# A change to a kernel

A Trainium2 kernel in raw Bass for eight cores. Each change is traced through the code before it is run; then its result is given, and at the end why.

## The inputs

From the reference program:

~~~python
kernel_name = 'mk_xattn_seq_d2_seqx_r8_3f70e7'
~~~

The reference program's inputs, by name, type and shape, before any split over the cores:

~~~text
x: float32 [32, 64, 256]
ctx_1024: float32 [32, 64, 128]
pos_1xS: int32 [1, 64]
mask_BxS_ik0: int32 [32, 64]
L0_xattn_W_mem: float32 [256, 128]
L0_xattn_W_gate: float32 [256, 512]
L0_xattn_b_gate: float32 [256]
L0_xattn_norm_w: float32 [256]
L1_xattn_ln_in_w: float32 [256]
L1_xattn_ln_post_attn_w: float32 [256]
L1_xattn_ln_post_cross_w: float32 [256]
L1_xattn_v_qkv: float32 [256, 768]
L1_xattn_l_qkv: float32 [256, 768]
L1_xattn_v_dense: float32 [256, 256]
L1_xattn_l_dense: float32 [256, 256]
L1_xattn_cq_w: float32 [256, 128]
L1_xattn_ckv_w: float32 [128, 256]
L1_xattn_cdense_w: float32 [128, 256]
L1_xattn_v_gate: float32 [256, 688]
L1_xattn_v_up: float32 [256, 688]
L1_xattn_v_down: float32 [688, 256]
L1_xattn_l_gate: float32 [256, 688]
L1_xattn_l_up: float32 [256, 688]
L1_xattn_l_down: float32 [688, 256]
~~~

## The kernel

This version passes the check below. Parts that the changes do not touch are left out, as marked.

~~~python
from contextlib import ExitStack
import concourse.bass as bass
from concourse import mybir
F32 = mybir.dt.float32
F32R = mybir.dt.float32r
I32 = mybir.dt.int32
ALU = mybir.AluOpType
ACT = mybir.ActivationFunctionType
AX_X = mybir.AxisListType.X
P = 128
B, S, D, C = 32, 64, 256, 128
CORES = 8
TOK = B * S // CORES
NT = TOK // P
KD = D // P
E = 2
HEADS = 16
HD, CHD = D // HEADS, C // HEADS
PAIRS = HEADS // 2
INNER = 688
FULL = INNER // P
LEFT = INNER - FULL * P
UNITS = FULL + 1
WIDE = 2 * P
PARTS = tuple(min(WIDE, INNER - at) for at in range(0, INNER, WIDE))
EPS = 1e-6
MASKED = -1e30
VB, CVB = 2 * HD + 2, 2 * CHD + 2
GU = 2 * INNER
QKV = 3 * D
STAGE = 8 * P
RING = 5
EPS_COL = D
AT_LN = P + S + 8
AT_TRIG = AT_LN + 3 * KD
AT_POS = AT_TRIG + 2 * HD
AT_MASK = AT_POS + S
FIXED = 5 * S
def build_program(nc, a, out):
    with ExitStack() as ctx:
        def sb(name, shape, dt=F32):
            return ctx.enter_context(nc.sbuf_tensor(name, shape, dt))
        def sem(name):
            return ctx.enter_context(nc.semaphore(name))
        def sems(name, n):
            return [sem(f"{name}{k}") for k in range(n)]
        qkv_hi, qkv_lo = sb("qkv_hi", [P, KD, E, QKV], F32R), sb("qkv_lo", [P, KD, E, QKV], F32R)
        gu_hi, gu_lo = sb("gu_hi", [P, KD * E * GU], F32R), sb("gu_lo", [P, KD * E * GU], F32R)
        down_hi, down_lo = sb("down_hi", [P, UNITS, E * D], F32R), sb("down_lo", [P, UNITS, E * D], F32R)
        stage = sb("stage", [P, RING, STAGE])
        w_late = sb("w_late", [P, 2 * C + KD * C + 2 * D])
        fixed = sb("fixed", [P, FIXED])
        dense_hi, dense_lo = sb("dense_hi", [P, KD, E * D], F32R), sb("dense_lo", [P, KD, E * D], F32R)
        with (nc.sbuf_tensor("xw", [P, KD * C + KD * TOK + TOK], F32) as xw,
              nc.sbuf_tensor("w_gate_x", [P, KD * D], F32) as w_gate_x,
              nc.sbuf_tensor("w_l0", [P, 2 * C + KD * D + 2 * D], F32) as w_l0,
              nc.sbuf_tensor("q0", [P, TOK], F32) as q0,
              nc.sbuf_tensor("p0", [P, 2, P], F32) as p0,
              nc.sbuf_tensor("am", [P, TOK], F32) as am,
              nc.sbuf_tensor("b_hi", [1, D], F32R) as b_hi,
              nc.sbuf_tensor("b_lo", [1, D], F32R) as b_lo,
              nc.sbuf_tensor("norm0", [P, D], F32) as norm0):
            pass
        h = sb("h", [P, NT, INNER])
        h_hi, h_lo = sb("h_hi", [P, UNITS, TOK], F32R), sb("h_lo", [P, UNITS, TOK], F32R)
        t_hi, t_lo = sb("t_hi", [P, KD, E, TOK], F32R), sb("t_lo", [P, KD, E, TOK], F32R)
        f = sb("f", [P, NT, D + 1])
        res = sb("res", [P, NT, D + 1])
        sm = sb("sm", [P, NT, 2, 512])
        v_tok = sb("v_tok", [P, NT, D])
        q_t = sb("q_t", [P, NT, 2, P])
        kblk = sb("kblk", [P, NT, 2, 2, P])
        vblk = sb("vblk", [P, NT, 2, PAIRS, VB])
        ckblk = sb("ckblk", [P, 4, TOK])
        cvblk = sb("cvblk", [P, NT, 2, PAIRS, CVB])
        ctx_n = sb("ctx_n", [P, NT, D])
        ctx_hi, ctx_lo = sb("ctx_hi", [P, NT, KD, P], F32R), sb("ctx_lo", [P, NT, KD, P], F32R)
        mi_hi, mi_lo = sb("mi_hi", [P, NT, D], F32R), sb("mi_lo", [P, NT, D], F32R)
        x2_t = sb("x2_t", [P, NT, KD, P])
        cq_t = sb("cq_t", [P, NT, P])
        cctx_n = sb("cctx_n", [P, NT, C])
        cctx_t = sb("cctx_t", [P, NT, P])
        y = sb("y", [P, NT, D])
        diag = sb("diag", [P, NT, E, P], F32R)
        ident, causal, consts = fixed[:, 0:P], fixed[:, P:P + S], fixed[:, P + S:P + S + 8]
        ln = fixed[:, AT_LN:AT_LN + 3 * KD].rearrange("p (n k) -> p n k", n=3)
        trig_tab = fixed[0:S, AT_TRIG:AT_TRIG + 2 * HD]
        pos_i = fixed[0:S, AT_POS:AT_POS + S].bitcast(I32)
        mask_in = fixed[:, AT_MASK:AT_MASK + 2 * NT].bitcast(I32).rearrange("p (n t) -> p n t", n=2)
        ident_r, minus_r, causal_r = sb("ident_r", [P, P], F32R), sb("minus_r", [P, P], F32R), sb("causal_r", [P, S], F32R)
        qkv_scale = sb("qkv_scale", [P, KD])
        b_row = sb("b_row", [1, D])
        ones_row = sb("ones_row", [1, P], F32R)
        mask_is1, pick, pick_half = sb("mask_is1", [P, 2, NT]), sb("pick", [P, E, NT]), sb("pick_half", [P, E, NT])
        pos_f, pos_neg = sb("pos_f", [S, S]), sb("pos_neg", [S, S])
        onehot = sb("onehot", [S, 2, S])
        trig, trig_s = sb("trig", [P, 2, HD]), sb("trig_s", [P, NT, 2, HD])
        top0, sum0 = sb("top0", [P, NT]), sb("sum0", [P, 2, NT])
        top = sb("top", [P, NT, 2, 8], F32R)
        inv = sb("inv", [P, NT, PAIRS, 2])
        mean_sq, rms = sb("mean_sq", [P, 4, NT]), sb("rms", [P, 4, NT])
        both, minus_half = sb("both", [P, NT]), sb("minus_half", [P, 1])
        idle = sb("idle", [P, 2 * P], F32R)
        ps = ctx.enter_context(nc.psum_tensor("ps", [P, 8, 512], F32))
        at_c = KD * C + KD * TOK
        w_mem, x_t = xw[:, 0:KD * C], xw[:, KD * C:at_c].rearrange("p (k n) -> p k n", k=KD)
        c_t, c_tok = xw[:, at_c:], w_l0[:, 0:2 * C].rearrange("p (b c) -> p b c", b=2)
        at_ctx = 2 * C + KD * D
        w_gate_m = w_l0[:, 2 * C:at_ctx]
        w_ctx = w_l0[:, at_ctx:]
        at_cq, at_cdense = 2 * C, 2 * C + KD * C
        w_ckv, w_cq = w_late[:, 0:2 * C], w_late[:, at_cq:at_cdense]
        w_cdense, ln_mlp = w_late[:, at_cdense:at_cdense + D], w_late[:, at_cdense + D:]
        def SC(t, c):
            return 4 * t + c
        def G(t):
            return 4 * t + 2
        def H(t):
            return 4 * t + 3
        def strip_bank(t, j):
            return (SC(t, 0), SC(t, 1), G(t), H(t))[j]
        def half_banks(t, c):
            return ps[:, strip_bank(t, 2 * c):strip_bank(t, 2 * c) + 2, 0:2 * P]
        def part_bank(t, j):
            return (SC(t, 0), SC(t, 1), G(t))[j]
        def turned_bank(t, j):
            return (H(t), SC(t, 0), SC(t, 1))[j]
        GM, TRIG, XT, Q0 = SC(0, 1), SC(0, 1), SC(1, 1), H(1)
        CK, CV = SC(0, 0), SC(0, 1)
        def tile(t):
            return slice(t * P, (t + 1) * P)
        def inner(n):
            return slice(0, P if n < FULL else LEFT)
        def blocks_of(j):
            return range(2 * j, 2 * j + (2 if j < len(PARTS) - 1 else UNITS - 2 * j))
        def gu_part(w, j, k, e):
            width = 2 * PARTS[j]
            at = KD * E * 2 * WIDE * j + (k * E + e) * width
            return w[:, at:at + width]
        chunks = [(a["w_qkv"][k, e], P, QKV, qkv_hi[:, k, e], qkv_lo[:, k, e]) for k in range(KD) for e in range(E)]
        DENSE_CHUNK = len(chunks)
        chunks += [(a["w_dense"], P, KD * E * D, dense_hi[:, :, :].rearrange("p k n -> p (k n)"),
                    dense_lo[:, :, :].rearrange("p k n -> p (k n)"))]
        GU_CHUNK = len(chunks)
        for j, width in enumerate(PARTS):
          for k in range(KD):
            at = KD * E * 2 * WIDE * j + k * E * 2 * width
            cols = slice(at, at + E * 2 * width)
            chunks.append((a["w_gu"][:, cols], P, cols.stop - cols.start, gu_hi[:, cols], gu_lo[:, cols]))
        DOWN_CHUNK = len(chunks)
        dh, dl = (w[:, 0:FULL].rearrange("p n c -> p (n c)") for w in (down_hi, down_lo))
        for n in range(0, FULL, 2):
            cols = slice(n * E * D, min(n + 2, FULL) * E * D)
            chunks.append((a["w_down"][:, cols], P, cols.stop - cols.start, dh[:, cols], dl[:, cols]))
        chunks.append((a["w_down_left"], LEFT, E * D, down_hi[0:LEFT, FULL], down_lo[0:LEFT, FULL]))
        def turn(n):
            return n // RING + 1
        def h_part(t, j):
            return h[:, t, j * WIDE:j * WIDE + PARTS[j]]
        def part_count(t, j):
            return t * len(PARTS) + j + 1
        def turned_parts(t, j):
            bank = ps[:, turned_bank(t, j), 0:2 * P].rearrange("p (n c) -> p n c", c=P)
            n = 2 * j
            if j < len(PARTS) - 1:
                return [(h_hi[:, n:n + 2, tile(t)], h_lo[:, n:n + 2, tile(t)], bank)]
            return [(h_hi[:, n, tile(t)], h_lo[:, n, tile(t)], bank[:, 0]),
                    (h_hi[0:LEFT, n + 1, tile(t)], h_lo[0:LEFT, n + 1, tile(t)], bank[0:LEFT, 1])]
        def down_chunk(n):
            return DOWN_CHUNK + (n // 2 if n < FULL else (FULL + 1) // 2)
        xw_in, fixed_in, gate_m_in, c_tok_in, gate_x_in, b_in, norm_in, late_in = (
            sem(n) for n in "xw_in fixed_in gate_m_in c_tok_in gate_x_in b_in norm_in late_in".split())
        stored = sem("stored")
        raw_in, w_hi_r, w_lo_r = (sems(n, RING) for n in "raw_in w_hi_r w_lo_r".split())
        zeroed, filled, scale_r, cq_w_r = sem("zeroed"), sem("filled"), sem("scale_r"), sem("cq_w_r")
        pos_done, trig_mm, trig_r, gm_mm, gm_r = (sem(n) for n in "pos_done trig_mm trig_r gm_mm gm_r".split())
        mask_set, is1, pick_v, picks, half_r, diag_r = (
            sem(n) for n in "mask_set is1 pick_v picks half_r diag_r".split())
        ck_mm, ck_r, cv_r = sem("ck_mm"), sem("ck_r"), sem("cv_r")
        idle_set, b_hi_r, b_lo_r = sem("idle_set"), sem("b_hi_r"), sem("b_lo_r")
        q0_mm, q0_r, sc0_mm, top0_r, low0_r, exp0_r, sum0_r, inv0_r, p0_r = (
            sem(n) for n in "q0_mm q0_r sc0_mm top0_r low0_r exp0_r sum0_r inv0_r p0_r".split())
        p0t_mm, p0t_r, am_mm, am_r, mcz_mm, tanh_r, gated, fused, g_r, xt_mm = (
            sem(n) for n in "p0t_mm p0t_r am_mm am_r mcz_mm tanh_r gated fused g_r xt_mm".split())
        sq_r, vsum_r, rms_r, x1_r = sems("sq_r", 4), sem("vsum_r"), sems("rms_r", 4), sem("x1_r")
        ft_mm, ft_hi, ft_lo, qk_mm, v_mm, v_r, vb_r = (
            sem(n) for n in "ft_mm ft_hi ft_lo qk_mm v_mm v_r vb_r".split())
        trigs_r, rope_parts, q_rope, k_rope, qt_mm, kt_mm, qt_r, kb_r = (
            sem(n) for n in "trigs_r rope_parts q_rope k_rope qt_mm kt_mm qt_r kb_r".split())
        s_mm, top_r, low_r, exp_r, pt_mm, pt_r = (sems(n, 2) for n in "s_mm top_r low_r exp_r pt_mm pt_r".split())
        pv_mm, inv_r, ctx_r = sems("pv_mm", 2), sems("inv_r", 2), sems("ctx_r", 2)
        ctxt_mm, ctx_hi_r, ctx_lo_r, dense_mm, x2_v, x2_r = (
            sem(n) for n in "ctxt_mm ctx_hi_r ctx_lo_r dense_mm x2_v x2_r".split())
        x2t_mm, x2t_r, cq_mm, cq_r = sem("x2t_mm"), sem("x2t_r"), sem("cq_mm"), sem("cq_r")
        cctxt_mm, cctxt_r, cd_mm, x3_r = sem("cctxt_mm"), sem("cctxt_r"), sem("cd_mm"), sem("x3_r")
        mi_r, mi_hi_r, mi_lo_r, mit_hi_mm, mit_lo_mm, mit_hi_r, mit_lo_r = (
            sem(n) for n in "mi_r mi_hi_r mi_lo_r mit_hi_mm mit_lo_mm mit_hi_r mit_lo_r".split())
        gu_mm, ht_mm, th_r, tg_r, h_r, h_hi_r, h_lo_r, down_mm, y_v, y_r = (
            sem(n) for n in "gu_mm ht_mm th_r tg_r h_r h_hi_r h_lo_r down_mm y_v y_r".split())
        def f32(ap):
            return ap.bitcast(F32)
        block = ctx.enter_context(nc.Block())
        @block.sync
        def _(sp):
            def load_chunk(n):
                src, rows, cols = chunks[n][:3]
                if n >= RING:
                    sp.wait_ge(w_lo_r[n % RING], turn(n - RING))
                sp.dma_start(stage[0:rows, n % RING, 0:cols], src).then_inc(raw_in[n % RING], 16)
            sp.dma_start(xw[:, :], a["xw"]).then_inc(xw_in, 16)
            sp.dma_start(fixed[:, :], a["fixed"]).then_inc(fixed_in, 16)
            sp.dma_start(w_l0[:, 2 * C:at_ctx + D], a["w_gate_m"]).then_inc(gate_m_in, 16)
            sp.dma_start(w_l0[:, 0:2 * C], a["c_tok"]).then_inc(c_tok_in, 16)
            sp.dma_start(w_gate_x[:, :], a["w_gate_x"]).then_inc(gate_x_in, 16)
            sp.dma_start(b_row[:, :], a["b_gate"]).then_inc(b_in, 16)
            load_chunk(0)
# ... lines 217 to 224 left out
                sp.wait_ge(y_r, t + 1)
                sp.dma_start(out[t], y[:, t, :]).then_inc(stored, 16)
            sp.wait_ge(stored, 16 * NT)
        @block.scalar
        def _(act):
            def copy(out_, in_, scale=1.0):
                return act.activation(out_, in_, ACT.Copy, scale=scale)
            def split_chunk(n):
                _, rows, cols, hi, _ = chunks[n]
                act.wait_ge(raw_in[n % RING], 16 * turn(n))
                copy(hi, stage[0:rows, n % RING, 0:cols]).then_inc(w_hi_r[n % RING], 1)
            def squares(n, t):
                return (sm[:, t, 0, :], sm[:, t, 1, :], kblk[:, t].rearrange("p m e n -> p (m e n)"),
                        vblk[:, t].rearrange("p b h c -> p (b h c)"))[n]
            def mean_square(n, t, x, width):
                act.activation(squares(n, t)[:, 0:width], x[:, t, 0:width],
                               ACT.Square, scale=float(D) ** -0.5,
                               accum_out=mean_sq[:, n, t:t + 1]).then_inc(sq_r[n], 1)
            def ck_blocks():
                act.wait_ge(ck_mm, 1)
                for m in range(4):
                    last = copy(ckblk[:, m, :], ps[:, CK, 0:TOK], consts[:, 2 + m:3 + m])
                last.then_inc(ck_r, 1)
            def q0_out(t):
                act.wait_ge(q0_mm, 1)
                copy(q0[:, tile(t)], ps[:, Q0, tile(t)], float(D) ** -0.5).then_inc(q0_r, 1)
            def bias_high():
                act.wait_ge(b_in, 16)
                copy(b_hi[:, :], b_row[:, :]).then_inc(b_hi_r, 1)
            def exp0(t):
                act.wait_ge(low0_r, t + 1)
                p = p0[:, 0, t * S:(t + 1) * S]
                act.activation(p, p, ACT.Exp).then_inc(exp0_r, 1)
            def gm_out():
                act.wait_ge(gm_mm, 1)
                copy(w_ctx[:, D:2 * D], ps[:, GM, 0:D]).then_inc(gm_r, 1)
            def p0_t_out(t):
                act.wait_ge(p0t_mm, t + 1)
                r = slice(64 * t, 64 * t + 64)
                copy(p0[r, 1, :], ps[r, SC(t, 0), 0:P]).then_inc(p0t_r, 1)
            def am_out(t):
                act.wait_ge(am_mm, t + 1)
                copy(am[:, tile(t)], ps[:, H(t), 0:P]).then_inc(am_r, 1)
            def trig_out():
                act.wait_ge(trig_mm, 1)
                copy(trig[:, :, :], ps[:, TRIG, 0:2 * HD]).then_inc(trig_r, 1)
            def mask_tables():
                act.wait_ge(fixed_in, 16)
                copy(ident_r[:, :], ident)
                copy(minus_r[:, :], ident, -1.0)
                copy(causal_r[:, :], causal).then_inc(mask_set, 1)
            def diagonals(t):
                act.wait_ge(picks, 1)
                for e in range(E):
                    last = copy(diag[:, t, e, :], ident, pick[:, e, t:t + 1])
                last.then_inc(diag_r, 1)
            def gate(t):
                act.wait_ge(mcz_mm, t + 1)
                act.activation(f[:, t, 0:D], ps[:, G(t), D:2 * D], ACT.Tanh, scale=0.5).then_inc(tanh_r, 1)
            def squares_f(t):
                act.wait_ge(fused, t + 1)
                mean_square(0, t, f, D + 1)
            def squares_g(t):
                act.wait_ge(g_r, t + 1)
                mean_square(1, t, res, D)
            def split_ft(t):
                act.wait_ge(ft_mm, t + 1)
                act.wait_ge(scale_r, 1)
                for k in range(KD):
                    copy(t_hi[:, k, :, tile(t)], ps[:, H(t), k * E * P:(k + 1) * E * P].rearrange("p (e n) -> p e n", e=E),
                         qkv_scale[:, k:k + 1]).then_inc(ft_hi, 1)
            def trig_scale(t):
                act.wait_ge(rms_r[1], t + 1)
                if t == 0:
                    act.wait_ge(trig_r, 1)
                copy(trig_s[:, t], trig[:, :, :], rms[:, 1, t:t + 1]).then_inc(trigs_r, 1)
            def residual(t):
                act.wait_ge(rms_r[0], t + 1)
                copy(res[:, t, 0:D], res[:, t, 0:D], rms[:, 0, t:t + 1]).then_inc(x1_r, 1)
            def values_out(t):
                act.wait_ge(v_mm, t + 1)
                act.wait_ge(rms_r[1], t + 1)
                copy(v_tok[:, t, :], ps[:, H(t), 0:D], rms[:, 1, t:t + 1]).then_inc(v_r, 1)
            def fill_vblk(t):
                act.wait_ge(v_r, t + 1)
                v = v_tok[:, t, :].rearrange("p (h e c) -> p h e c", h=PAIRS, e=2)
                for b in range(2):
                    for e in range(2):
                        last = copy(vblk[64 * e:64 * e + 64, t, b, :, e * HD:(e + 1) * HD], v[64 * b:64 * b + 64, :, e, :])
                last.then_inc(vb_r, 1)
            def q_out(t):
                act.wait_ge(qt_mm, t + 1)
                copy(q_t[:, t, :, :], ps[:, G(t), 0:2 * P]).then_inc(qt_r, 1)
            def probs(t, k, c):
                act.wait_ge(low_r[k], 2 * t + c + 1)
                if k == 1:
                    act.wait_ge(rms_r[2], t + 1)
                act.activation(sm[:, t, c, :].rearrange("p (j n) -> p j n", j=2), half_banks(t, c), ACT.Exp, scale=float(HD) ** -0.5 if k == 0 else rms[:, 2, t:t + 1]
                               ).then_inc(exp_r[k], 1)
            def probs_t_out(t, k, c):
                act.wait_ge(pt_mm[k], 2 * t + c + 1)
                copy(sm[:, t, c, :], ps[:, SC(t, c), :]).then_inc(pt_r[k], 1)
            def ctx_t_out(t):
                act.wait_ge(ctxt_mm, t + 1)
                copy(ctx_hi[:, t], ps[:, G(t), 0:D].rearrange("p (k n) -> p k n", k=KD)).then_inc(ctx_hi_r, 1)
            def squares_x2(t):
                act.wait_ge(x2_r, t + 1)
                mean_square(2, t, res, D + 1)
            def x2_t_out(t):
                act.wait_ge(x2t_mm, t + 1)
                copy(x2_t[:, t], ps[:, G(t), 0:D]).then_inc(x2t_r, 1)
            def cq_out(t):
                act.wait_ge(cq_mm, t + 1)
                copy(cq_t[:, t, :], ps[:, G(t), 2 * P:3 * P], float(CHD) ** -0.5).then_inc(cq_r, 1)
            def cctx_t_out(t):
                act.wait_ge(cctxt_mm, t + 1)
                copy(cctx_t[:, t, :], ps[:, G(t), 3 * P:4 * P]).then_inc(cctxt_r, 1)
            def squares_x3(t):
                act.wait_ge(x3_r, t + 1)
                mean_square(3, t, res, D + 1)
            def mi_high(t):
                act.wait_ge(mi_r, t + 1)
                act.wait_ge(rms_r[3], t + 1)
                copy(mi_hi[:, t, :], f[:, t, 0:D], rms[:, 3, t:t + 1]).then_inc(mi_hi_r, 1)
            def mi_high_out(t):
                act.wait_ge(mit_hi_mm, t + 1)
                copy(t_hi[:, :, :, tile(t)], ps[:, G(t), :].rearrange("p (k e n) -> p k e n", k=KD, e=E)
                     ).then_inc(mit_hi_r, 1)
            def tanh_part(t, j):
                act.wait_ge(gu_mm, part_count(t, j))
                act.activation(h_part(t, j), ps[:, part_bank(t, j), 0:PARTS[j]], ACT.Tanh, scale=0.5).then_inc(th_r, 1)
            def split_h(t, j):
                act.wait_ge(ht_mm, part_count(t, j))
                for hi, _, turned in turned_parts(t, j):
                    last = copy(hi, turned)
                last.then_inc(h_hi_r, 1)
            act.preload_act_table(ACT.Exp)
            q0_out(0)
            q0_out(1)
            bias_high()
            exp0(0)
            exp0(1)
            diagonals(0)
            diagonals(1)
            gm_out()
            p0_t_out(0)
            p0_t_out(1)
            am_out(0)
            am_out(1)
            split_chunk(1)
            gate(0)
            trig_out()
            gate(1)
            split_chunk(2)
            split_ft(0)
            squares_f(0)
            squares_g(0)
            split_ft(1)
            squares_f(1)
            squares_g(1)
            mask_tables()
            trig_scale(0)
            values_out(0)
            fill_vblk(0)
            trig_scale(1)
            q_out(0)
# ... lines 391 to 452 left out
        def _(dve):
            def split_hi(n):
                _, rows, cols, hi, _ = chunks[n]
                dve.wait_ge(raw_in[n % RING], 16 * turn(n))
                dve.tensor_copy(hi, stage[0:rows, n % RING, 0:cols]).then_inc(w_hi_r[n % RING], 1)
            def split_lo(n):
                _, rows, cols, hi, lo = chunks[n]
                dve.wait_ge(w_hi_r[n % RING], turn(n))
                dve.tensor_tensor(lo, stage[0:rows, n % RING, 0:cols], f32(hi), ALU.subtract).then_inc(w_lo_r[n % RING], 1)
            def lo_part(out_, full, hi_part):
                return dve.tensor_tensor(out_, full, f32(hi_part), ALU.subtract)
            def weighted_sum(out_, in0, factor, in1):
                return dve.scalar_tensor_tensor(out=out_, in0=in0, scalar=factor, in1=in1, op0=ALU.mult, op1=ALU.add)
            def idle_zeros():
                dve.memset(f32(idle[:, :]), 0.0).then_inc(idle_set, 1)
            def fixed_columns():
                for x in (f, res):
                    dve.memset(x[:, :, EPS_COL:EPS_COL + 1], (EPS * D) ** 0.5)
                dve.memset(f32(ones_row[:, :]), 1.0).then_inc(zeroed, 1)
            def ones_in_blocks():
                dve.wait_ge(zeroed, 2)
                for e in range(2):
                    dve.memset(vblk[64 * e:64 * e + 64, :, :, :, 2 * HD + e:2 * HD + e + 1], 1.0)
                    last = dve.memset(cvblk[64 * e:64 * e + 64, :, :, :, 2 * CHD + e:2 * CHD + e + 1], 1.0)
                last.then_inc(filled, 1)
            def less_top0(t):
                src, p, highest = ps[:, SC(t, 0), 0:S], p0[:, 0, t * S:(t + 1) * S], top0[:, t:t + 1]
                dve.wait_ge(sc0_mm, t + 1)
                dve.tensor_reduce(highest, src, AX_X, ALU.max).then_inc(top0_r, 1)
                dve.wait_ge(top0_r, t + 1)
                dve.tensor_tensor(p, src, highest.to_broadcast([P, S]), ALU.subtract).then_inc(low0_r, 1)
            def shares0(t):
                p, total, inverse = p0[:, 0, t * S:(t + 1) * S], sum0[:, 0, t:t + 1], sum0[:, 1, t:t + 1]
                dve.wait_ge(exp0_r, t + 1)
                dve.tensor_reduce(total, p, AX_X, ALU.add).then_inc(sum0_r, 1)
                dve.wait_ge(sum0_r, t + 1)
                dve.reciprocal(inverse, total).then_inc(inv0_r, 1)
                dve.wait_ge(inv0_r, t + 1)
                dve.tensor_tensor(p, p, inverse.to_broadcast([P, S]), ALU.mult).then_inc(p0_r, 1)
            def mask_bits():
                dve.wait_ge(fixed_in, 16)
                dve.tensor_scalar(mask_is1[:, :, :], mask_in, 1.0, None, ALU.is_equal).then_inc(is1, 1)
            def pick_first():
                dve.wait_ge(is1, 1)
                dve.scalar_tensor_tensor(out=pick[:, 0, :], in0=mask_is1[:, 0, :], scalar=consts[:, 6:7],
                                         in1=mask_is1[:, 1, :], op0=ALU.mult, op1=ALU.mult).then_inc(pick_v, 1)
            def pick_second():
                dve.wait_ge(pick_v, 1)
                dve.tensor_scalar(pick[:, 1, :], pick[:, 0, :], -1.0, 1.0, ALU.mult, ALU.add).then_inc(picks, 1)
            def picks_half():
                dve.wait_ge(picks, 1)
                dve.tensor_scalar(pick_half[:, :, :], pick[:, :, :], 0.5, None, ALU.mult).then_inc(half_r, 1)
            def bias_low():
                dve.wait_ge(b_hi_r, 1)
                lo_part(b_lo[:, :], b_row[:, :], b_hi[:, :]).then_inc(b_lo_r, 1)
            def positions():
                dve.wait_ge(fixed_in, 16)
                dve.tensor_copy(pos_f[:, :], pos_i).then_inc(pos_done, 1)
                dve.wait_ge(pos_done, 1)
                dve.tensor_scalar(pos_neg[:, :], pos_f[:, :], 0.0, float(S), ALU.is_lt, ALU.mult).then_inc(pos_done, 1)
                dve.wait_ge(pos_done, 2)
                dve.tensor_tensor(pos_f[:, :], pos_f[:, :], pos_neg[:, :], ALU.add).then_inc(pos_done, 1)
                dve.wait_ge(pos_done, 3)
                dve.tensor_scalar(pos_f[:, :], pos_f[:, :], 0.0, float(S - 1), ALU.max, ALU.min).then_inc(pos_done, 1)
                dve.wait_ge(pos_done, 4)
                dve.tensor_scalar(onehot[:, :, :], pos_f[:, :].unsqueeze(1).to_broadcast([S, 2, S]),
                                  consts[0:S, 7:8], None, ALU.is_equal).then_inc(pos_done, 1)
            def fuse(t):
                x = f[:, t, 0:D]
                dve.wait_ge(tanh_r, t + 1)
                dve.scalar_tensor_tensor(out=x, in0=x, scalar=1.0, in1=ps[:, G(t), 0:D],
                                         op0=ALU.add, op1=ALU.mult).then_inc(gated, 1)
                dve.wait_ge(gated, t + 1)
                dve.wait_ge(xt_mm, 1)
                weighted_sum(x, x, 0.5, ps[:, XT, t * D:(t + 1) * D]).then_inc(fused, 1)
            def weigh(t):
                dve.wait_ge(fused, t + 1)
                dve.wait_ge(norm_in, 16)
                dve.tensor_tensor(res[:, t, 0:D], f[:, t, 0:D], norm0[:, :], ALU.mult).then_inc(g_r, 1)
            def split_ft(t):
                dve.wait_ge(ft_hi, KD * (t + 1))
                for k in range(KD):
                    dve.scalar_tensor_tensor(
                        out=t_lo[:, k, :, tile(t)], in0=ps[:, H(t), k * E * P:(k + 1) * E * P].rearrange("p (e n) -> p e n", e=E),
                        scalar=qkv_scale[:, k:k + 1], in1=f32(t_hi[:, k, :, tile(t)]), op0=ALU.mult, op1=ALU.subtract
                    ).then_inc(ft_lo, 1)
            def rotary(t, part):
                dve.wait_ge(trigs_r, t + 1)
                dve.wait_ge(qk_mm, t + 1)
                cols = slice(part * D, (part + 1) * D)
                ra, rb, qk = sm[:, t, 0, cols], ps[:, SC(t, part), 0:D], ps[:, G(t), cols]
                dve.tensor_tensor(ra.rearrange("p (h c) -> p h c", c=HD), qk.rearrange("p (h c) -> p h c", c=HD),
# ... lines 545 to 553 left out
            def k_out(t):
                dve.wait_ge(kt_mm, t + 1)
                k = ps[:, H(t), D:2 * D].rearrange("p (m n) -> p m n", m=2)
                dve.tensor_tensor(kblk[:, t], k.unsqueeze(2).to_broadcast([P, 2, 2, P]),
                                  consts[:, 0:2].unsqueeze(1).unsqueeze(3).to_broadcast([P, 2, 2, P]), ALU.mult).then_inc(kb_r, 1)
            def highest(t, k, c):
                dve.wait_ge(s_mm[k], 2 * t + c + 1)
                dve.tensor_reduce(top[:, t, c, :].rearrange("p (j g) -> p j g", j=2),
                                  half_banks(t, c).rearrange("p j (g s) -> p j g s", s=S), AX_X, ALU.max).then_inc(top_r[k], 1)
# ... lines 563 to 573 left out
            def cv_blocks():
                dve.wait_ge(ck_mm, 1)
                cv = ps[:, CV, 0:TOK].rearrange("p (t h e c) -> p t h e c", t=NT, h=PAIRS, e=2)
                for b in range(2):
                    for e in range(2):
                        last = dve.tensor_copy(cvblk[64 * e:64 * e + 64, :, b, :, e * CHD:(e + 1) * CHD],
                                    cv[64 * b:64 * b + 64, :, :, e, :])
                last.then_inc(cv_r, 1)
            def ctx_t_low(t):
                dve.wait_ge(ctx_hi_r, t + 1)
                lo_part(ctx_lo[:, t], ps[:, G(t), 0:D].rearrange("p (k n) -> p k n", k=KD), ctx_hi[:, t]).then_inc(ctx_lo_r, 1)
            def add_dense(t):
                dve.wait_ge(x1_r, t + 1)
                dve.wait_ge(dense_mm, t + 1)
                dve.wait_ge(picks, 1)
                weighted_sum(res[:, t, 0:D], ps[:, H(t), 0:D], pick[:, 0, t:t + 1], res[:, t, 0:D]).then_inc(x2_v, 1)
                dve.wait_ge(x2_v, t + 1)
                weighted_sum(res[:, t, 0:D], ps[:, H(t), D:2 * D], pick[:, 1, t:t + 1], res[:, t, 0:D]).then_inc(x2_r, 1)
            def x3_weigh(t):
                dve.wait_ge(x3_r, t + 1)
                dve.wait_ge(late_in, 16)
                dve.tensor_tensor(f[:, t, 0:D], res[:, t, 0:D], ln_mlp, ALU.mult).then_inc(mi_r, 1)
            def add_cross(t):
                dve.wait_ge(cd_mm, t + 1)
                dve.tensor_tensor(res[:, t, 0:D], ps[:, H(t), 0:D], res[:, t, 0:D], ALU.add).then_inc(x3_r, 1)
            def mi_low(t):
                dve.wait_ge(mi_hi_r, t + 1)
                dve.scalar_tensor_tensor(out=mi_lo[:, t, :], in0=f[:, t, 0:D], scalar=rms[:, 3, t:t + 1],
                                         in1=f32(mi_hi[:, t, :]), op0=ALU.mult, op1=ALU.subtract).then_inc(mi_lo_r, 1)
            def mi_low_out(t):
                dve.wait_ge(mit_lo_mm, t + 1)
                dve.tensor_copy(t_lo[:, :, :, tile(t)], ps[:, H(t), :].rearrange("p (k e n) -> p k e n", k=KD, e=E)
                                ).then_inc(mit_lo_r, 1)
            def mlp(t, j):
                x, width, bank = h_part(t, j), PARTS[j], ps[:, part_bank(t, j), :]
                dve.wait_ge(th_r, part_count(t, j))
                dve.scalar_tensor_tensor(out=x, in0=x, scalar=1.0, in1=bank[:, 0:width],
                                         op0=ALU.add, op1=ALU.mult).then_inc(tg_r, 1)
                dve.wait_ge(tg_r, part_count(t, j))
                dve.tensor_tensor(x, x, bank[:, width:2 * width], ALU.mult).then_inc(h_r, 1)
            def h_low(t, j):
                dve.wait_ge(h_hi_r, part_count(t, j))
                for hi, lo, turned in turned_parts(t, j):
                    last = lo_part(lo, turned, hi)
                last.then_inc(h_lo_r, 1)
            def result(t):
                dve.wait_ge(half_r, 1)
                dve.wait_ge(down_mm, t + 1)
                weighted_sum(res[:, t, 0:D], ps[:, H(t), 0:D], pick_half[:, 0, t:t + 1], res[:, t, 0:D]).then_inc(y_v, 1)
                dve.wait_ge(y_v, t + 1)
                second = ps[:, H(t), D:2 * D]
                if t == NT - 1:
                    second = ps[:, G(t), 0:D]
                    dve.wait_ge(down_mm, t + 2)
                weighted_sum(y[:, t, :], second, pick_half[:, 1, t:t + 1], res[:, t, 0:D]).then_inc(y_r, 1)
            idle_zeros()
            fixed_columns()
            ones_in_blocks()
            less_top0(0)
            mask_bits()
            pick_first()
            less_top0(1)
            shares0(0)
            pick_second()
            shares0(1)
            picks_half()
            bias_low()
            positions()
            split_hi(0)
            split_lo(0)
            split_lo(1)
            fuse(0)
            weigh(0)
            fuse(1)
            split_hi(3)
            split_ft(0)
            weigh(1)
            split_ft(1)
            rotary(0, 1)
            rotary(0, 0)
            k_out(0)
            rotary(1, 1)
            rotary(1, 0)
            highest(0, 0, 0)
            highest(0, 0, 1)
# ... lines 659 to 698 left out
            def split_lo(n):
                _, rows, cols, hi, lo = chunks[n]
                pool.wait_ge(w_hi_r[n % RING], turn(n))
                pool.tensor_tensor(lo, stage[0:rows, n % RING, 0:cols], f32(hi), ALU.subtract).then_inc(w_lo_r[n % RING], 1)
            def root(n, t):
                pool.wait_ge(sq_r[n], t + 1)
                pool.tensor_tensor(rms[:, n, t:t + 1], mean_sq[:, n, t:t + 1], minus_half[:, :], ALU.pow
                                   ).then_inc(rms_r[n], 1)
            def root_both(t):
                pool.wait_ge(sq_r[0], t + 1)
                pool.wait_ge(sq_r[1], t + 1)
                pool.tensor_scalar(both[:, t:t + 1], mean_sq[:, 0, t:t + 1], EPS, mean_sq[:, 1, t:t + 1],
                                   ALU.mult, ALU.add).then_inc(vsum_r, 1)
                pool.wait_ge(vsum_r, t + 1)
                pool.tensor_tensor(rms[:, 1, t:t + 1], both[:, t:t + 1], minus_half[:, :], ALU.pow
                                   ).then_inc(rms_r[1], 1)
            def zero_blocks():
                pool.memset(minus_half[:, :], -0.5)
                pool.memset(vblk[:, :, :, :, :], 0.0)
                pool.memset(cvblk[:, :, :, :, :], 0.0).then_inc(zeroed, 1)
            def qkv_scales():
                pool.wait_ge(fixed_in, 16)
                pool.tensor_tensor(qkv_scale[:, :], ln[:, 0, :], ln[:, 2, :], ALU.mult).then_inc(scale_r, 1)
            def cross_q_weights():
                pool.wait_ge(late_in, 16)
                for k in range(KD):
                    last = pool.tensor_tensor(w_cq[:, k * C:(k + 1) * C], w_cq[:, k * C:(k + 1) * C],
                                              ln[:, 1, k:k + 1].to_broadcast([P, C]), ALU.mult)
                last.then_inc(cq_w_r, 1)
# ... lines 728 to 752 left out
        def _(pe):
            def mm(o, lhs, rhs, start=True, stop=True):
                return pe.matmul(o, lhs, rhs, start=start, stop=stop, skip_group_check=True)
            def product(o, lh, ll, rh, rl, start=False, stop=False):
                mm(o, lh, rh, start, False)
                mm(o, lh, rl, False, False)
                return mm(o, ll, rh, False, stop)
            def keep_warm(n, bank):
                for _ in range(n):
                    mm(ps[:, bank, 0:2 * P], idle[:, 0:P], idle[:, :])
            def idle_product(bank):
                mm(ps[:, bank, 0:2 * P], idle[:, 0:P], idle[:, :])
            def warm_start():
                idle_product(H(0))
            def warm_gate():
                pe.wait_ge(p0t_r, 1)
                idle_product(SC(0, 0))
            def warm_keys(t):
                pe.wait_ge(v_r, t + 1)
                idle_product(H(t))
            def warm_half(t, k):
                pe.wait_ge(exp_r[k], 2 * t + 1)
                idle_product(SC(t, 1))
            def warm_probs(t, k):
                pe.wait_ge(exp_r[k], 2 * t + 2)
                idle_product(G(t))
            def warm_dense(t):
                pe.wait_ge(ctx_lo_r, t + 1)
                idle_product(G(t))
            def warm_cross(t):
                pe.wait_ge(x2_r, t + 1)
                idle_product(H(t))
            def warm_norm():
                pe.wait_ge(pt_r[1], 1)
                idle_product(SC(0, 0))
            def gate_bias(t):
                pe.wait_ge(zeroed, 2)
                pe.wait_ge(b_lo_r, 1)
                for part in (b_hi, b_lo):
                    mm(ps[:, G(t), D:2 * D], ones_row[:, :], part[:, :], False, False)
            def q0_product():
                pe.wait_ge(xw_in, 16)
                for k in range(KD):
                    last = mm(ps[:, Q0, 0:TOK], w_mem[:, k * C:(k + 1) * C], x_t[:, k, :], k == 0, k == KD - 1)
                last.then_inc(q0_mm, 1)
            def gm_product():
                pe.wait_ge(gate_m_in, 16)
                for k in range(KD):
                    last = mm(ps[:, GM, 0:D], w_mem[:, k * C:(k + 1) * C], w_gate_m[:, k * D:(k + 1) * D], k == 0, k == KD - 1)
                last.then_inc(gm_mm, 1)
            def trig_product():
                pe.wait_ge(pos_done, 5)
                pe.wait_ge(gm_r, 1)
                mm(ps[:, TRIG, 0:2 * HD], onehot[:, :, :], trig_tab).then_inc(trig_mm, 1)
            def gate_x(t, k):
                pe.wait_ge(gate_x_in, 16)
                z = ps[:, G(t), D:2 * D]
                mm(z, x_t[:, k, tile(t)], w_gate_x[:, k * D:(k + 1) * D], k == 0, False)
            def x_tokens():
                pe.wait_ge(xw_in, 16)
                pe.wait_ge(fixed_in, 16)
                for t in range(NT):
                    for k in range(KD):
                        at = (t * KD + k) * P
                        last = pe.transpose(ps[:, XT, at:at + P], x_t[:, k, tile(t)], ident)
                last.then_inc(xt_mm, 1)
            def scores0(t):
                pe.wait_ge(q0_r, t + 1)
                for b in range(2):
                    c = slice(t * P + b * S, t * P + (b + 1) * S)
                    last = mm(ps[64 * b:64 * b + 64, SC(t, 0), 0:S], q0[:, c], c_t[:, c])
                last.then_inc(sc0_mm, 1)
            def probs0_t(t):
                pe.wait_ge(p0_r, t + 1)
                pe.wait_ge(fixed_in, 16)
                r = slice(64 * t, 64 * t + 64)
                p = p0[:, 0, t * S:(t + 1) * S]
                if t == 0:
                    last = pe.transpose(ps[r, SC(t, 0), 0:P], p, ident)
                else:
                    last = mm(ps[r, SC(t, 0), 0:P], p, ident)
                last.then_inc(p0t_mm, 1)
            def attend0(t):
                pe.wait_ge(p0t_r, t + 1)
                pe.wait_ge(c_tok_in, 16)
                if t == NT - 1:
                    pe.wait_ge(q0_r, NT)
                r = slice(64 * t, 64 * t + 64)
                for b in range(2):
                    last = mm(ps[:, H(t), b * S:(b + 1) * S], c_tok[r, b, :], p0[r, 1, b * S:(b + 1) * S])
                last.then_inc(am_mm, 1)
            def context_gate(t):
                pe.wait_ge(gm_r, 1)
                pe.wait_ge(am_r, t + 1)
                pe.wait_ge(gate_m_in, 16)
                mm(ps[:, G(t), :], am[:, tile(t)], w_ctx, False, True).then_inc(mcz_mm, 1)
            def ctx_kv():
                pe.wait_ge(late_in, 16)
                pe.wait_ge(pv_mm[0], 1)
                mm(ps[:, CK, 0:TOK], w_ckv[:, 0:C], c_t)
                for t in range(NT):
                    last = mm(ps[:, CV, t * P:(t + 1) * P], c_t[:, tile(t)], w_ckv[:, C:2 * C])
                last.then_inc(ck_mm, 1)
            def fused_t(t):
                pe.wait_ge(fused, t + 1)
                pe.wait_ge(diag_r, t + 1)
                for k in range(KD):
                    last = mm(ps[:, H(t), k * E * P:(k + 1) * E * P], f[:, t, k * P:(k + 1) * P], f32(diag[:, t]))
                last.then_inc(ft_mm, 1)
            def qkv_high(t, k):
                pe.wait_ge(ft_hi, KD * t + k + 1)
                for e in range(E):
                    pe.wait_ge(w_lo_r[(k * E + e) % RING], turn(k * E + e))
                    mm(ps[:, G(t), :], t_hi[:, k, e, tile(t)], qkv_hi[:, k, e, 0:2 * D], k + e == 0, False)
                    mm(ps[:, G(t), :], t_hi[:, k, e, tile(t)], qkv_lo[:, k, e, 0:2 * D], False, False)
            def qkv_low(t):
                for k in range(KD):
                    pe.wait_ge(ft_lo, KD * t + k + 1)
                    for e in range(E):
                        last = mm(ps[:, G(t), :], t_lo[:, k, e, tile(t)], qkv_hi[:, k, e, 0:2 * D], False, k + e == KD + E - 2)
                last.then_inc(qk_mm, 1)
            def qkv_values(t):
                pe.wait_ge(ft_lo, KD * (t + 1))
                w = slice(2 * D, 3 * D)
                for k in range(KD):
                    for e in range(E):
                        last = product(ps[:, H(t), 0:D], t_hi[:, k, e, tile(t)], t_lo[:, k, e, tile(t)], qkv_hi[:, k, e, w],
                                       qkv_lo[:, k, e, w], k + e == 0, k + e == KD + E - 2)
                last.then_inc(v_mm, 1)
            def mask(t, idle_products=0):
                if t == 0:
                    pe.wait_ge(mask_set, 1)
                    pe.wait_ge(am_r, 1)
                keep_warm(idle_products, SC(t, 0))
                pe.wait_ge(q_rope, t + 1)
                pe.wait_ge(k_rope, t + 1)
                causal_rows(t, 0)
            def causal_rows(t, c):
                for j in range(2 * c, 2 * c + 2):
                    mm(ps[:, strip_bank(t, j), 0:2 * P], ident_r[:, :],
                       causal_r[:, :].unsqueeze(1).to_broadcast([P, 4, S]), True, False)
            def keys_t(t, idle_products=0):
                pe.wait_ge(v_r, t + 1)
                keep_warm(idle_products, H(t))
                pe.wait_ge(k_rope, t + 1)
                for i in range(2, 4):
                    last = pe.transpose(ps[:, H(t), i * P:(i + 1) * P], sm[:, t, 0, i * P:(i + 1) * P], ident)
                last.then_inc(kt_mm, 1)
            def queries_t(t):
                pe.wait_ge(q_rope, t + 1)
                for i in range(2):
                    last = pe.transpose(ps[:, G(t), i * P:(i + 1) * P], sm[:, t, 0, i * P:(i + 1) * P], ident)
                last.then_inc(qt_mm, 1)
            def scores(t):
                pe.wait_ge(qt_r, t + 1)
                pe.wait_ge(kb_r, t + 1)
                causal_rows(t, 1)
                for m in range(2):
                    for j in range(4):
                        for b in range(2):
                            r, s = slice(32 * j, 32 * j + 32), slice(b * S, (b + 1) * S)
                            last = mm(ps[64 * b:64 * b + 64, strip_bank(t, j), m * P:(m + 1) * P], q_t[r, t, m, s],
                                      kblk[r, t, m, :, s], False, True)
                        if m == 1 and j % 2 == 1:
                            last.then_inc(s_mm[0], 1)
            def cross_scores(t):
                pe.wait_ge(cq_r, t + 1)
                pe.wait_ge(ck_r, 1)
                pe.wait_ge(cv_r, 1)
                for j in range(4):
                    for b in range(2):
                        r, s = slice(32 * j, 32 * j + 32), slice(b * S, (b + 1) * S)
                        last = mm(ps[64 * b:64 * b + 64, strip_bank(t, j), 0:2 * P], cq_t[r, t, s],
                                  ckblk[r, :, t * P + b * S:t * P + (b + 1) * S])
                    if j % 2 == 1:
                        last.then_inc(s_mm[1], 1)
            def less_top(t, k, c):
                pe.wait_ge(top_r[k], 2 * t + c + 1)
                for j in range(2):
                    last = mm(ps[:, strip_bank(t, 2 * c + j), 0:2 * P], minus_r[:, :],
                              top[:, t, c, 4 * j:4 * j + 4].unsqueeze(2).to_broadcast([P, 4, S]), False, True)
                last.then_inc(low_r[k], 1)
            def probs_t(t, k, c):
                pe.wait_ge(exp_r[k], 2 * t + c + 1)
                for i in range(4):
                    last = pe.transpose(ps[:, SC(t, c), i * P:(i + 1) * P], sm[:, t, c, i * P:(i + 1) * P], ident)
                last.then_inc(pt_mm[k], 1)
# ... lines 940 to 957 left out
            def context_t(t):
                pe.wait_ge(ctx_r[0], t + 1)
                for k in range(KD):
                    last = pe.transpose(ps[:, G(t), k * P:(k + 1) * P], ctx_n[:, t, k * P:(k + 1) * P], ident)
                last.then_inc(ctxt_mm, 1)
            def dense(t):
                pe.wait_ge(w_lo_r[DENSE_CHUNK % RING], turn(DENSE_CHUNK))
                pe.wait_ge(ctx_hi_r, t + 1)
                for k in range(KD):
                    mm(ps[:, H(t), :], ctx_hi[:, t, k, :], dense_hi[:, k, :], k == 0, False)
                    mm(ps[:, H(t), :], ctx_hi[:, t, k, :], dense_lo[:, k, :], False, False)
                pe.wait_ge(ctx_lo_r, t + 1)
                for k in range(KD):
                    last = mm(ps[:, H(t), :], ctx_lo[:, t, k, :], dense_hi[:, k, :], False, k == KD - 1)
                last.then_inc(dense_mm, 1)
            def cross_input_t(t):
                pe.wait_ge(x2_r, t + 1)
                for k in range(KD):
                    last = pe.transpose(ps[:, G(t), k * P:(k + 1) * P], res[:, t, k * P:(k + 1) * P], ident)
                last.then_inc(x2t_mm, 1)
            def cross_q(t):
                pe.wait_ge(x2t_r, t + 1)
                pe.wait_ge(cq_w_r, 1)
                for k in range(KD):
                    last = mm(ps[:, G(t), 2 * P:3 * P], w_cq[:, k * C:(k + 1) * C], x2_t[:, t, k, :], k == 0, k == KD - 1)
                last.then_inc(cq_mm, 1)
            def cross_context_t(t):
                pe.wait_ge(ctx_r[1], t + 1)
                pe.transpose(ps[:, G(t), 3 * P:4 * P], cctx_n[:, t, :], ident).then_inc(cctxt_mm, 1)
            def cross_dense(t):
                pe.wait_ge(cctxt_r, t + 1)
                mm(ps[:, H(t), 0:D], cctx_t[:, t, :], w_cdense).then_inc(cd_mm, 1)
            def mlp_input_t(t):
                pe.wait_ge(mi_hi_r, t + 1)
                for k in range(KD):
                    last = mm(ps[:, G(t), k * E * P:(k + 1) * E * P], mi_hi[:, t, k * P:(k + 1) * P], diag[:, t])
                last.then_inc(mit_hi_mm, 1)
                pe.wait_ge(mi_lo_r, t + 1)
                pe.wait_ge(x3_r, t + 1)
                for k in range(KD):
                    last = mm(ps[:, H(t), k * E * P:(k + 1) * E * P], mi_lo[:, t, k * P:(k + 1) * P], diag[:, t])
                last.then_inc(mit_lo_mm, 1)
            def gate_up(t, j):
                pe.wait_ge(mit_hi_r, t + 1)
                o = ps[:, part_bank(t, j), 0:2 * PARTS[j]]
                for k in range(KD):
                    n = GU_CHUNK + KD * j + k
                    pe.wait_ge(w_lo_r[n % RING], turn(n))
                    for e in range(E):
                        mm(o, t_hi[:, k, e, tile(t)], gu_part(gu_hi, j, k, e), k + e == 0, False)
                        mm(o, t_hi[:, k, e, tile(t)], gu_part(gu_lo, j, k, e), False, False)
                pe.wait_ge(mit_lo_r, t + 1)
                for k in range(KD):
                    for e in range(E):
                        last = mm(o, t_lo[:, k, e, tile(t)], gu_part(gu_hi, j, k, e), False, k + e == KD + E - 2)
                last.then_inc(gu_mm, 1)
            def turn_h(t, j):
                pe.wait_ge(h_r, part_count(t, j))
                for n in blocks_of(j):
                    r = inner(n)
                    width, at = r.stop, (n - 2 * j) * P
                    last = pe.transpose(ps[0:width, turned_bank(t, j), at:at + P], h[:, t, n * P:n * P + width], ident)
                last.then_inc(ht_mm, 1)
            def down(t):
                parts = [(H(t), slice(0, E * D))] if t < NT - 1 else [(H(t), slice(0, D)), (G(t), slice(D, E * D))]
                for bank, cols in parts:
                    for n in range(UNITS):
                        if t == 0:
                            pe.wait_ge(w_lo_r[down_chunk(n) % RING], turn(down_chunk(n)))
                        if bank == H(t) and n % 2 == 0:
                            pe.wait_ge(h_lo_r, part_count(t, n // 2))
                        r = inner(n)
                        last = product(ps[:, bank, 0:cols.stop - cols.start], h_hi[r, n, tile(t)], h_lo[r, n, tile(t)],
                                       down_hi[r, n, cols], down_lo[r, n, cols], n == 0, n == UNITS - 1)
                    last.then_inc(down_mm, 1)
            pe.wait_ge(idle_set, 1)
# ... lines 1034 to 1233 left out
def kernel(**inputs):
    import numpy as np
    import concourse.bacc as bacc
    from concourse.bass_utils import run_bass_kernel_spmd as run
    v = {n: np.ascontiguousarray(x) for n, x in inputs.items()}
    def by_k(w):
        return w.reshape(-1, P, w.shape[1]).transpose(1, 0, 2).reshape(P, -1)
    x, cx = v["x"].reshape(CORES, TOK, D), v["ctx_1024"].reshape(CORES, TOK, C)
    x_t = x.transpose(0, 2, 1).reshape(CORES, KD, P, TOK).transpose(0, 2, 1, 3).reshape(CORES, P, KD * TOK)
    w_mem = np.broadcast_to(by_k(v["L0_xattn_W_mem"]), (CORES, P, KD * C))
    ctx_tok = cx.reshape(CORES, NT, 2, S, C).transpose(0, 1, 3, 2, 4).reshape(CORES, P, 2 * C)
    types = v["mask_BxS_ik0"].reshape(-1)
    split = {
        "xw": np.concatenate([w_mem, x_t, cx.transpose(0, 2, 1)], axis=2),
        "c_tok": ctx_tok,
    }
# ... lines 1250 to 1283 left out
    mask = np.stack([types, np.roll(types, -1)]).reshape(2, CORES, NT, P).transpose(1, 3, 0, 2)
    tables = np.broadcast_to(fixed, (CORES, P, FIXED)).copy()
    tables[:, :, AT_MASK:AT_MASK + 2 * NT] = np.ascontiguousarray(mask.astype(np.int32)).view(np.float32).reshape(CORES, P, 2 * NT)
    split["fixed"] = tables
    shared = {
        "w_gate_x": by_k(wg[:D]), "w_gate_m": w_gate_m, "norm": np.broadcast_to(v["L0_xattn_norm_w"], (P, D)), "w_late": w_late, "w_dense": w_dense, "w_qkv": w_qkv, "w_gu": w_gu, "w_down": by_k(downs[:FULL * P]),
        "w_down_left": downs[FULL * P:], "b_gate": v["L0_xattn_b_gate"].reshape(1, D),
    }
    shared = {n: np.ascontiguousarray(x) for n, x in shared.items()}
    per_core = [{n: np.ascontiguousarray(x[c]) for n, x in split.items()} for c in range(CORES)]
    nc = bacc.Bacc("TRN2", target_bir_lowering=False, num_devices=1)
    a = {n: nc.dram_tensor(f"in_{n}", x.shape, mybir.dt.from_np(x.dtype), kind="ExternalInput").ap()
         for n, x in {**shared, **per_core[0]}.items()}
    out = nc.dram_tensor("out_y", (NT, P, D), F32, kind="ExternalOutput").ap()
# ... lines 1298 to 1302 left out
~~~

## The check

Each version is built for the chip and then run in the instruction-level simulator with its race detector on. The run must end, and the outputs must be finite and agree with the reference within bounds. A version can fail by a data race, a semaphore race, a deadlock, NaN or inf, wrong values, a read of memory that it has not written, or a refusal by the build. The simulator fills memory that was never written with NaN and refuses most reads of bytes that still belong to an earlier tile.

## Change 1, to the kernel above

~~~diff
--- before.py
+++ after.py
@@ -53,6 +53,10 @@
         dense_hi, dense_lo = sb("dense_hi", [P, KD, E * D], F32R), sb("dense_lo", [P, KD, E * D], F32R)
         with (nc.sbuf_tensor("xw", [P, KD * C + KD * TOK + TOK], F32) as xw,
               nc.sbuf_tensor("w_gate_x", [P, KD * D], F32) as w_gate_x,
+              nc.sbuf_tensor("gx_hi", [P, KD * D], F32R) as gx_hi,
+              nc.sbuf_tensor("gx_lo", [P, KD * D], F32R) as gx_lo,
+              nc.sbuf_tensor("x_hi", [P, KD, TOK], F32R) as x_hi,
+              nc.sbuf_tensor("x_lo", [P, KD, TOK], F32R) as x_lo,
               nc.sbuf_tensor("w_l0", [P, 2 * C + KD * D + 2 * D], F32) as w_l0,
               nc.sbuf_tensor("q0", [P, TOK], F32) as q0,
               nc.sbuf_tensor("p0", [P, 2, P], F32) as p0,
@@ -177,6 +181,7 @@
         mask_set, is1, pick_v, picks, half_r, diag_r = (
             sem(n) for n in "mask_set is1 pick_v picks half_r diag_r".split())
         ck_mm, ck_r, cv_r = sem("ck_mm"), sem("ck_r"), sem("cv_r")
+        x_hi_r, x_lo_r, gx_hi_r, gx_lo_r = (sem(n) for n in "x_hi_r x_lo_r gx_hi_r gx_lo_r".split())
         idle_set, b_hi_r, b_lo_r = sem("idle_set"), sem("b_hi_r"), sem("b_lo_r")
         q0_mm, q0_r, sc0_mm, top0_r, low0_r, exp0_r, sum0_r, inv0_r, p0_r = (
             sem(n) for n in "q0_mm q0_r sc0_mm top0_r low0_r exp0_r sum0_r inv0_r p0_r".split())
@@ -248,6 +253,12 @@
             def q0_out(t):
                 act.wait_ge(q0_mm, 1)
                 copy(q0[:, tile(t)], ps[:, Q0, tile(t)], float(D) ** -0.5).then_inc(q0_r, 1)
+            def x_high():
+                act.wait_ge(xw_in, 16)
+                copy(x_hi[:, :, :], x_t).then_inc(x_hi_r, 1)
+            def gate_x_high():
+                act.wait_ge(gate_x_in, 16)
+                copy(gx_hi[:, :], w_gate_x[:, :]).then_inc(gx_hi_r, 1)
             def bias_high():
                 act.wait_ge(b_in, 16)
                 copy(b_hi[:, :], b_row[:, :]).then_inc(b_hi_r, 1)
@@ -361,6 +372,8 @@
             act.preload_act_table(ACT.Exp)
             q0_out(0)
             q0_out(1)
+            x_high()
+            gate_x_high()
             bias_high()
             exp0(0)
             exp0(1)
@@ -502,6 +515,12 @@
             def picks_half():
                 dve.wait_ge(picks, 1)
                 dve.tensor_scalar(pick_half[:, :, :], pick[:, :, :], 0.5, None, ALU.mult).then_inc(half_r, 1)
+            def x_low():
+                dve.wait_ge(x_hi_r, 1)
+                lo_part(x_lo[:, :, :], x_t, x_hi[:, :, :]).then_inc(x_lo_r, 1)
+            def gate_x_low():
+                dve.wait_ge(gx_hi_r, 1)
+                lo_part(gx_lo[:, :], w_gate_x[:, :], gx_hi[:, :]).then_inc(gx_lo_r, 1)
             def bias_low():
                 dve.wait_ge(b_hi_r, 1)
                 lo_part(b_lo[:, :], b_row[:, :], b_hi[:, :]).then_inc(b_lo_r, 1)
@@ -629,6 +648,8 @@
             idle_zeros()
             fixed_columns()
             ones_in_blocks()
+            x_low()
+            gate_x_low()
             less_top0(0)
             mask_bits()
             pick_first()
@@ -805,9 +826,10 @@
                 pe.wait_ge(gm_r, 1)
                 mm(ps[:, TRIG, 0:2 * HD], onehot[:, :, :], trig_tab).then_inc(trig_mm, 1)
             def gate_x(t, k):
-                pe.wait_ge(gate_x_in, 16)
-                z = ps[:, G(t), D:2 * D]
-                mm(z, x_t[:, k, tile(t)], w_gate_x[:, k * D:(k + 1) * D], k == 0, False)
+                pe.wait_ge(x_lo_r, 1)
+                pe.wait_ge(gx_lo_r, 1)
+                n = slice(k * D, (k + 1) * D)
+                product(ps[:, G(t), D:2 * D], x_hi[:, k, tile(t)], x_lo[:, k, tile(t)], gx_hi[:, n], gx_lo[:, n], k == 0)
             def x_tokens():
                 pe.wait_ge(xw_in, 16)
                 pe.wait_ge(fixed_in, 16)
~~~

### Trace

1. The diff, hunk by hunk.
 - Allocation: `gx_hi`, `gx_lo`, `x_hi`, `x_lo` join the `with (...): pass` group, F32R, 512 elements per partition each.
 - Semaphores: `x_hi_r`, `x_lo_r`, `gx_hi_r`, `gx_lo_r`.
 - ACT functions `x_high`, `gate_x_high`: read `x_t` and `w_gate_x`, write the hi parts.
 - ACT order: both are placed between `q0_out(1)` and `bias_high()`.
 - DVE functions `x_low`, `gate_x_low`: write the lo parts.
 - DVE order: both are placed between `ones_in_blocks()` and `less_top0(0)`.
 - PE `gate_x`: three products per k into `ps[:, G(t), D:2 * D]`, behind `x_lo_r` and `gx_lo_r`.

2. Writers of the new names. `copy(x_hi[:, :, :], x_t)` follows `act.wait_ge(xw_in, 16)`. `copy(gx_hi[:, :], w_gate_x[:, :])` follows `gate_x_in` at 16. `lo_part` reads hi after `x_hi_r` or `gx_hi_r` reaches 1. PE waits for both lo counts; these imply the hi parts. Each new semaphore has one increment and one threshold, 1. The operands lie in SBUF, `x_t` is [P, 2, 256] as is `x_hi`, and both inputs of each subtraction start at partition 0. This closes.

3. Can the new waits form a cycle? PE `q0_product` needs only `xw_in`; ACT `q0_out` then passes and reaches `x_high`. DVE reaches `x_low` after `zeroed` reaches 2, one from DVE's own memset and one from Pool's `zero_blocks`. Then `gate_x_high` needs a DMA only, and `gate_x_low` follows. `less_top0(0)` needs `scores0`, fed by `q0_r`, which ACT raises before `x_high`. PE's call order is left out, so only a `gate_x` placed before `q0_product` would close a cycle; no printed line shows that.

4. Accumulation in G(t). At k=0, `product(..., k == 0)` passes `start=True` to its first matmul only; the five other products over both k values add. `gate_bias` and `context_gate` keep `start=False`. The Trainium skill's PSUM page says the first matmul clears the bank's bits on the quadrants written. The old code also started once, at k=0, on the same output, so the clearing is unchanged relative to its neighbours.

5. What memory do the new tensors occupy? The group is opened and closed at `pass`, and `h = sb("h", ...)` comes next, so later tensors reuse those bytes. Offsets are counted from the group's start. Sizes are all multiples of 32 bytes, and `[1, D]` tensors take their bytes on every partition.
 Old group: xw 4096, w_gate_x 2048, w_l0 5120, q0 1024, p0 1024, am 1024, b_hi 1024, b_lo 1024, norm0 1024; total 17408.
 Later tensors: h 2·688·4 = 5504, at 0–5504; h_hi 6·256·4 = 6144, at 5504–11648; h_lo 6144, at 11648–17792; t_hi 2·2·256·4 = 4096, at 17792–21888; t_lo at 21888–25984.
 The old group ended at 17408, inside h, h_hi and h_lo, which the MLP alone writes.

6. New layout: xw 0–4096, w_gate_x –6144, gx_hi –8192, gx_lo –10240, x_hi –12288, x_lo –14336, w_l0 –19456, q0 –20480, p0 –21504, am –22528, b_hi –23552, b_lo –24576, norm0 24576–25600. The growth is 8192 bytes, and the group now reaches into t_hi and t_lo, both written before the attention stage. The end, 25600, stays below 25984, so `f` is untouched and the peak is not raised past later allocations.

7. Does `t_hi` destroy something live? It covers the tail of w_l0 (`w_ctx` from its column 96), q0, p0 and the first 384 bytes of am. ACT writes it in `split_ft(0)`, after `gate(0)` and `gate(1)`. `gate(1)` waits `mcz_mm` at 2, so both `context_gate` products have read `am` and `w_ctx`. `am_out(1)`, earlier on ACT, waits `am_mm` at 2, so `attend0` has read p0. `scores0(1)` leads to `low0_r` at 2, awaited in `exp0(1)`, so q0 has been read. These overlaps close on `act.wait_ge(mcz_mm, t + 1)` and its predecessors.

8. Does `t_lo` destroy am, b_hi or b_lo? Its first writer is DVE `split_ft(0)`, behind `ft_hi` at 2, which ACT raises after `mcz_mm` reached 2. am is therefore finished. `gate_bias` adds into the group that `context_gate` ends with `stop=True`; its place in PE's order is left out, but the TensorE page gives matmuls completion in program order, so a bias issued before that product is covered.

9. And norm0? In t_lo's terms it occupies 24576−21888 = 2688 to 3712. DVE `split_ft(0)` writes `t_lo[:, k, :, tile(t)]`: slot (k·2+e)·1024, first 512 bytes. That gives 0–512, 1024–1536, 2048–2560, 3072–3584. The last, k=1 e=1, lies inside norm0: bytes 384–896 of it, columns 96 to 223.
 The printed DVE order is `fuse(0)`, `weigh(0)`, `fuse(1)`, `split_hi(3)`, `split_ft(0)`, `weigh(1)`, `split_ft(1)`. `weigh(0)` reads norm0 intact. `weigh(1)` reads `norm0[:, :]` immediately after `split_ft(0)`. The collision falls on every schedule, because both instructions sit on one queue in this order.

10. Is the write at least ordered with that read? `weigh(1)` waits `fused` at 2, raised by `fuse(1)` before the write, and `norm_in` at 16, reached before `weigh(0)`. Neither follows `ft_lo`, the only increment on the `split_ft` write. The VectorE page states that the pipeline flush does not make a same-engine read-after-write safe and that AWS's compiler treats one as needing a semaphore. The two accesses to columns 96–223 are thus an unordered write and read. The kernel places such waits elsewhere, as in `dve.wait_ge(gated, t + 1)`.

11. The consequence in values: with either outcome of the race the intent is lost. Once the write lands, `f[:, 1, 96:224]` is multiplied by tiny low parts of the transposed f in place of the norm weights. Tile 1's residual and `mean_sq` then go wrong, a finite error.

12. Remaining overlaps. `weigh(1)` precedes `split_ft(1)`, whose tile 1 slots overlap norm0 too; no wait orders that write after the read. gx and x parts lie under h_hi and h_lo, written in the MLP, long after `gate_x`. The gx and x overlaps close.

13. Weighing: one certain fault, the alias of norm0 with t_lo. It would appear first as an unordered write and read on VectorE, met while the race detector watches, before outputs can be compared. A refused read of norm0 ranks second, should same-engine accesses escape the detector. The forecast is a data race.

Verdict before the run: it fails with a data race (chance of passing: 4 in 100).

### Result

The version failed with a data race.

~~~text
RaceCondition: Single-core race (core 0)
READ(norm0) without proper synchronization with prior op WRITE(t_lo) which is DVE instruction #41, but this READ is only synchronized with DVE instructions through #38.
Prior Instruction I-383 : DVE TensorScalarPtr out=[dt.float32r@t_lo_set+512:[[1024, 128], [256, 2], [1, 128]]] in=[dt.float32@ps_set+1792:[[4096, 128], [1, 256]], dt.float32@qkv_scale_set+1:[[2, 128], [1, 1]], dt.float32@t_hi_set+512:[[1024, 128], [256, 2], [1, 128]]] op0=AluOpType.mult reverse0=False op1=AluOpType.subtract reverse1=False apply_transpose=False is_tensor_scalar_addr=False is_scalar_tensor_tensor=True is_tensor_tensor_scan=False negate_second_output=False  update:S[ft_lo]++1
Current Instruction I-386 : DVE TensorTensor wait:S[norm_in]>=16 out=[dt.float32@res_set+257:[[514, 128], [1, 256]]] in=[dt.float32@f_set+257:[[514, 128], [1, 256]], dt.float32@norm0_set:[[256, 128], [1, 256]]] op=AluOpType.mult  update:S[g_r]++1
~~~

## Trying a fix

Step 9 found this fault. The READ(norm0) is `weigh(1)`, I-386; the WRITE(t_lo), I-383, is DVE instruction #41, `split_ft(0)` at k=1, offset 512, whose e=1 slice hits norm0. The read is ordered only through DVE #38. The repair moves norm0 out of t_lo, since waiting would keep destroyed weights.

~~~diff
--- before.py
+++ after.py
@@ -54,8 +54,4 @@
         with (nc.sbuf_tensor("xw", [P, KD * C + KD * TOK + TOK], F32) as xw,
               nc.sbuf_tensor("w_gate_x", [P, KD * D], F32) as w_gate_x,
-              nc.sbuf_tensor("gx_hi", [P, KD * D], F32R) as gx_hi,
-              nc.sbuf_tensor("gx_lo", [P, KD * D], F32R) as gx_lo,
-              nc.sbuf_tensor("x_hi", [P, KD, TOK], F32R) as x_hi,
-              nc.sbuf_tensor("x_lo", [P, KD, TOK], F32R) as x_lo,
               nc.sbuf_tensor("w_l0", [P, 2 * C + KD * D + 2 * D], F32) as w_l0,
               nc.sbuf_tensor("q0", [P, TOK], F32) as q0,
@@ -64,5 +60,9 @@
               nc.sbuf_tensor("b_hi", [1, D], F32R) as b_hi,
               nc.sbuf_tensor("b_lo", [1, D], F32R) as b_lo,
-              nc.sbuf_tensor("norm0", [P, D], F32) as norm0):
+              nc.sbuf_tensor("norm0", [P, D], F32) as norm0,
+              nc.sbuf_tensor("gx_hi", [P, KD * D], F32R) as gx_hi,
+              nc.sbuf_tensor("gx_lo", [P, KD * D], F32R) as gx_lo,
+              nc.sbuf_tensor("x_hi", [P, KD, TOK], F32R) as x_hi,
+              nc.sbuf_tensor("x_lo", [P, KD, TOK], F32R) as x_lo):
             pass
         h = sb("h", [P, NT, INNER])
~~~

The old tensors return to bytes 0 to 17408, with norm0 at 16384 to 17408 under h_lo. The four new ones take 17408 to 25600, so the total is unchanged. They now lie mainly under t_hi and t_lo, whose first writes follow mcz_mm at 2; the gate_x products must precede that count, likely in the left-out PE order. A later value or ordering fault could still have been hidden, but the known overlaps close. Chance of passing: 92 in 100.

The patched version passed the check.

The passing run confirms that moving the four split tensors behind `norm0` clears the race. The patched version was not run on a chip. It cures the fault: `norm0` is back under `h_lo`, and no wait is added. Every part of the change stays, and the 25600 bytes are the same. The forecast guessed at left-out lines, the PE order of `gate_x`; the pass fits that guess. The two hunks are one move, tested together.

## Why change 1 failed

The rule is that a scoped tensor's bytes may be rewritten only after its last reader. The printed allocation order and offsets give the aliasing. The VectorE page says the flush does not make a same-engine read-after-write safe.

A chip would be harmed (not run): the write precedes the read, and wherever it has landed the norm weights are gone. In the passing original, the placement below `t_lo` protected the same DVE order.

The trace in hindsight. The forecast before the first run was right. Step 9 decided it with the layout of step 6, and step 10 supplied the missing wait; 21888, 24576, 384 and 896 recount correctly.

Step 11 is false in "with either outcome of the race the intent is lost": a read that beats the write gets the true norm weights.

Step 3's doubt is settled: the failing run reached I-386, past `fuse(1)`, so no cycle held the gate. Step 8 leaned on the left-out place of `gate_bias`. I-383 also overlaps `b_lo` and drew no report, so that order likely holds. Step 12's late overlaps with `h_hi` and `h_lo` were not reached in the failing version. In the patched version the four tensors lie elsewhere, from the last 384 bytes of `h_lo` into `t_lo`, and that placement passed.

To carry over. When tensors are added to a scoped group whose bytes later tensors reuse, recompute every following member's offset and match each new overlap's first writer against the old tensor's last reader, including two instructions on one VectorE queue.
